# A change to a kernel

A Trainium2 kernel in Tile. Each change is traced through the code before it is run; then its result is given, and at the end why.

## The inputs

From the reference program:

~~~python
kernel_name = 'mk_xattn_ffn_d1_seqx_r4_aff8f9'
~~~

The reference program's inputs, by name, type and shape:

~~~text
x: float32 [4, 512, 512]
ctx_1024: float32 [4, 512, 256]
fside_BxSx2_0: float32 [4, 512, 2]
L0_xattn_Wq: float32 [512, 512]
L0_xattn_Wkv: float32 [256, 1024]
L0_xattn_Wout: float32 [512, 512]
L0_xattn_bout: float32 [512]
L0_ffn_w_fc: float32 [2048, 512]
L0_ffn_w_proj: float32 [512, 2048]
~~~

## The kernel

This version passes the check below.

~~~python
import math
from contextlib import ExitStack
import concourse.bass as bass
import concourse.tile as tile
from concourse import mybir
from concourse._compat import with_exitstack
from concourse.masks import make_identity
F32 = mybir.dt.float32
F32R = mybir.dt.float32r
AF = mybir.ActivationFunctionType
ALU = mybir.AluOpType
AX = mybir.AxisListType
P = 128
HD = 16
HP = 32
KS = 4 * HD
HG = 4
EPS_LN = 1e-5
EPS = 1e-6
Q_B = 128.0
ROPE_BASE = 10000.0
TWO_PI_HI = 6.28125
TWO_PI_LO = 2.0 * math.pi - 6.28125
ROUND = 1.5 * 2.0**23
SIN_MAX = 3.1415925
@with_exitstack
def xattn_ffn(
    ctx: ExitStack,
    tc: tile.TileContext,
    x: bass.AP,
    ctxT: bass.AP,
    pos: bass.AP,
    wq: bass.AP,
    wkv: bass.AP,
    wout: bass.AP,
    bout: bass.AP,
    wfcT: bass.AP,
    wprojT: bass.AP,
    out: bass.AP,
):
    nc = tc.nc
    B, S, D = x.shape
    C = ctxT.shape[1]
    F = wfcT.shape[1]
    NT = S // P
    NTT = B * NT
    KD, KC, KF = D // P, C // P, F // P
    NH = D // HD
    NG = NH // HG
    NS = 4
    NU = NT * HG // 2
    LEAD = 12
    FIRST = 10
    NES = 4
    VS = HD + 1
    FB = F // 512
    WARM = 24
    XH = 3
    RATE, RATE_END = 1.3, 1.1
    UB = 5
    PSUM = bass.MemoryType.PSUM
    const = ctx.enter_context(tc.tile_pool(name="const", bufs=1))
    big = ctx.enter_context(tc.tile_pool(name="big", bufs=1))
    small = ctx.enter_context(tc.tile_pool(name="small", bufs=4))
    dram = ctx.enter_context(tc.tile_pool(name="dram", bufs=1, space=bass.MemoryType.DRAM))
    x_sb = big.tile([P, NTT, D], F32, name="x_sb")
    wq_sb = big.tile([P, KD, D], F32, name="wq_sb", tag="w0")
    wkv_sb = big.tile([P, KC, 2 * D], F32, name="wkv_sb", tag="w1")
    wout_sb = big.tile([P, KD, D], F32, name="wout_sb")
    bout_sb = const.tile([P, D], F32, name="bout_sb")
    wfc_d = dram.tile([D, F], F32, name="wfc_d")
    wproj_d = dram.tile([F, D], F32, name="wproj_d")
    q_st, k_st = {}, {}
    q_d = [dram.tile([4 * D, S], F32, name=f"q_d{b}") for b in range(B)]
    k_d = [dram.tile([4 * D, S], F32, name=f"k_d{b}") for b in range(B)]
    av_d = [dram.tile([NG * P, S], F32, name=f"av_d{b}") for b in range(B)]
    rden_d = [dram.tile([NH, S], F32, name=f"rden_d{b}") for b in range(B)]
    trig_d = dram.tile([2, B, 2, HD // 2, S], F32, name="trig_d")
    attn = ExitStack()
    apool = attn.enter_context(tc.tile_pool(name="apool", bufs=2))
    ps_s = attn.enter_context(tc.tile_pool(name="ps_s", bufs=3, space=PSUM))
    ps_v = attn.enter_context(tc.tile_pool(name="ps_v", bufs=1, space=PSUM))
    ps_t = attn.enter_context(tc.tile_pool(name="ps_t", bufs=1, space=PSUM))
    ordered = {
        mybir.EngineType.PE,
        mybir.EngineType.DVE,
        mybir.EngineType.Activation,
        mybir.EngineType.SP,
        mybir.EngineType.Pool,
    }
    order = tc.manual_schedule(engines=ordered)
    order.__enter__()
    def load_x(b, t0=0, n=NT):
        nc.sync.dma_start(
            x_sb[:, b * NT + t0 : b * NT + t0 + n, :],
            x[b, t0 * P : (t0 + n) * P, :].rearrange("(t p) d -> p t d", p=P),
        )
    ctx_tiles = {}
    def load_ctx(b):
        ctx_tiles[b] = apool.tile([P, KC, S], F32, name=f"c_sb{b}", tag="c_sb", bufs=1)
        nc.sync.dma_start(ctx_tiles[b], ctxT[b].rearrange("(k p) s -> p k s", p=P))
    def load_columns(dst, w, c0, c1):
        nc.sync.dma_start(dst[:, :, c0:c1], w[:, c0:c1].rearrange("(k p) n -> p k n", p=P))
    NC = HD // 2
    W0 = S // NC
    first_sb = apool.tile([P, D], F32, name="first_sb", tag="low", bufs=1)
    pick = first_sb[:, 0 : 2 * P].rearrange("p (n m) -> p n m", n=2)
    by_chunk, by_row = first_sb[:, 2 * P : 2 * P + NC], first_sb[:, 2 * P + NC : 2 * P + 3 * NC]
    trig_sb = apool.tile([P, 4, B, W0], F32, name="trig_sb", tag="es", bufs=NES)
    def load_pos(queue, b):
        queue.dma_start(
            trig_sb[:, 0, b, :],
            pos[b]
            .rearrange("a (c w) -> (a c) w", c=NC)
            .unsqueeze(0)
            .to_broadcast([P // 2 // NC, 2 * NC, W0]),
        )
    for b in range(B):
        load_pos(nc.scalar, b)
    for t in range(NT):
        load_x(0, t, 1)
    load_ctx(0)
    load_columns(wkv_sb, wkv, 0, P)
    load_columns(wq_sb, wq, 0, P)
    load_columns(wkv_sb, wkv, P, D)
    load_columns(wq_sb, wq, P, D)
    load_columns(wkv_sb, wkv, D, 2 * D)
    load_x(1)
    ones = const.tile([P, P], F32, name="ones")
    nc.gpsimd.memset(ones, 1.0)
    ident = const.tile([P, P], F32, name="ident")
    make_identity(nc, ident)
    mhalf = const.tile([P, NT], F32, name="mhalf")
    nc.gpsimd.memset(mhalf, -0.5)
    row = apool.tile([P, P], F32, name="row", tag="avs", bufs=1)
    r4 = row.rearrange("p (n i c) -> p n i c", n=2, i=4)
    for i in range(4):
        nc.gpsimd.memset(r4[:, :, i, :], ROPE_BASE ** (-i / 4.0))
    col = const.tile([P, 2], F32, name="col")
    nc.gpsimd.memset(col[0 : P // 2, 1:2], math.pi / 2)
    nc.gpsimd.memset(col[P // 2 : P, 1:2], 0.0)
    nc.vector.tensor_tensor(row, row, ident, ALU.mult)
    nc.vector.tensor_reduce(col[:, 0:1], row, AX.X, ALU.add)
    nc.vector.tensor_reduce(by_chunk, ident.rearrange("p (x c) -> p c x", c=NC), AX.X, ALU.add)
    nc.vector.tensor_reduce(by_row, ident.rearrange("p (x c) -> p x c", c=NC), AX.X, ALU.add)
    for n, e, sign in ((0, 0, 1.0), (0, 1, 1.0), (1, 0, -1.0), (1, 1, 1.0)):
        nc.vector.tensor_scalar(
            pick[:, n, :].rearrange("p (h e f) -> p e h f", e=2, f=NC)[:, e],
            by_row[:, n * NC : (n + 1) * NC].unsqueeze(1).to_broadcast([P, P // HD, NC]),
            sign,
            None,
            ALU.mult,
        )
    mparts = []
    for i in range(2):
        mp = apool.tile([P, NT, P], F32, name=f"mparts{i}", tag=f"mparts{i}", bufs=1)
        nc.gpsimd.memset(mp, 0.0)
        mparts.append(mp)
    sel_col = const.tile([P, 2], F32, name="sel_col")
    sel = const.tile([P, 2, P], F32R, name="sel")
    def make_sel():
        nc.vector.tensor_reduce(
            sel_col,
            ident.rearrange("p (h c) -> p h c", h=2)[:, :, 0:4].rearrange(
                "p h (l r) -> p r h l", r=2
            ),
            AX.XY,
            ALU.add,
        )
        for r in range(2):
            nc.vector.tensor_scalar(sel[:, r, :], ones, sel_col[:, r : r + 1], None, ALU.mult)
    VW = NH * VS + HD
    va = []
    for i in range(2):
        va_i = big.tile([P, NT, VW], F32, name=f"va{i}", tag=f"va{i}")
        nc.gpsimd.memset(va_i, 1.0)
        va.append(va_i)
    def rstd(var, scale, eps, n, name):
        r = small.tile([P, n], F32, name=name, tag=f"rstd{n}")
        if prologue[0]:
            nc.vector.tensor_scalar(r, var, eps, None, ALU.add)
            nc.gpsimd.tensor_tensor(r, r, mhalf[:, :n], ALU.pow)
            return r
        nc.gpsimd.tensor_scalar(r, var, scale, eps, ALU.mult, ALU.add)
        nc.gpsimd.tensor_tensor(r, r, mhalf[:, :n], ALU.pow)
        return r
    trig = big.tile([P, 2, 2, S], F32, name="trig", tag="w5")
    def angles(ang, at, turns):
        e = nc.vector
        e.tensor_scalar(ang, at, col[:, 0:1], col[:, 1:2], ALU.mult, ALU.add)
        e.tensor_scalar(turns, ang, 0.5 / math.pi, ROUND, ALU.mult, ALU.add)
        e.tensor_scalar(turns, turns, ROUND, None, ALU.subtract)
        for part in (TWO_PI_HI, TWO_PI_LO):
            e.scalar_tensor_tensor(ang, turns, -part, ang, ALU.mult, ALU.add)
        e.tensor_scalar(ang, ang, SIN_MAX, -SIN_MAX, ALU.min, ALU.max)
    def first_trig():
        at, ang, turns, sines = (trig_sb[:, n, 0, :] for n in range(4))
        angles(ang, at, turns)
        nc.scalar.activation(sines, ang, AF.Sin)
        wide = apool.tile([P, S], F32, name="wide", tag="sl")
        nc.vector.tensor_tensor(
            wide.rearrange("p (c w) -> p c w", c=NC),
            sines.unsqueeze(1).to_broadcast([P, NC, W0]),
            by_chunk.unsqueeze(2).to_broadcast([P, NC, W0]),
            ALU.mult,
        )
        tp = ps_s.tile([P, 2, S], F32, name="trig_p", tag="s")
        for n in range(2):
            product(tp[:, n, :], pick[:, n, :], wide, True, True)
        for n in range(2):
            nc.scalar.copy(trig[:, 0, n, :], tp[:, n, :])
    def trig_tables():
        at, ang, turns, sines = (trig_sb[:, n, 1:B, :] for n in range(4))
        half = P // 2
        angles(ang, at, turns)
        def store():
            nc.scalar.activation(sines, ang, AF.Sin)
            nc.scalar.activation(turns[half:, :], ang[half:, :], AF.Sin, scale=-1.0)
            for n, j, src in ((0, 0, sines), (0, 1, sines), (1, 0, turns), (1, 1, sines)):
                nc.sync.dma_start(
                    trig_d[n, 1:B, j].rearrange("b r (c w) -> (r c) b w", w=W0),
                    src[n * half : (n + 1) * half, :],
                )
        return store
    def load_trig(b):
        for n in range(2):
            nc.sync.dma_start(
                trig[:, b % 2, n, :],
                trig_d[n, b]
                .rearrange("j r t -> (j r) t")
                .unsqueeze(0)
                .to_broadcast([P // HD, HD, S]),
            )
    later = {}, {}
    def put_off(k, f, end=0):
        later[end].setdefault(k, []).append(f)
    def run(k, end=0):
        for f in later[end].pop(k, []):
            f()
    def bank(name, spare=False):
        if spare:
            return ps_v.tile([P, S], F32, name=name, tag="v")
        if prologue[0]:
            return ps_s.tile([P, 2, S], F32, name=name, tag="s")[:, 0, :]
        return ps_t.tile([P, S], F32, name=name, tag="t")
    prologue = [True]
    norms = {}
    def norm1(b, t):
        if t == 0:
            norms[b] = [small.tile([P, NT, 2], F32, name=f"mv1_{b}", tag="mv1")]
        mv = norms[b][0]
        st = small.tile([P, 6], F32, name=f"st1_{b}_{t}", tag="st1")
        nc.vector.bn_stats(st, x_sb[:, b * NT + t, :])
        nc.vector.bn_aggr(mv[:, t, :], st)
        if t == NT - 1:
            norms[b].append(rstd(mv[:, :, 1], 1.0, EPS_LN, NT, f"r1_{b}"))
    xh, xT = {}, {}
    def normed(b, t):
        tt = b * NT + t
        mv, r = norms[b]
        tag, bufs = ("oth", 2) if (b, t) == (0, XH) else ("xh", XH)
        xh[b, t] = apool.tile([P, D], F32, name=f"xh{tt}", tag=tag, bufs=bufs)
        nc.vector.tensor_scalar(
            xh[b, t], x_sb[:, tt, :], mv[:, t, 0:1], r[:, t : t + 1], ALU.subtract, ALU.mult
        )
    def add_bias(b, t):
        nc.gpsimd.tensor_tensor(
            x_sb[:, b * NT + t, :], x_sb[:, b * NT + t, :], bout_sb, ALU.add
        )
    def product(p, w, x, start, stop):
        for j in range(P // HP):
            nc.tensor.matmul(
                p[j * HP : (j + 1) * HP, :],
                w[:, j * HP : (j + 1) * HP],
                x,
                start=start,
                stop=stop,
            )
    class Chore:
        def __init__(self, name, steps, step, post, cost=1.0, ready=0):
            self.name, self.steps, self.step, self.post = name, steps, step, post
            self.cost, self.ready, self.done = cost, ready, 0
            self.spare = False
        def go(self):
            if self.done == 0:
                self.p = bank(self.name, self.spare)
            self.step(self.p, self.done)
            self.done += 1
            return self.done == self.steps
    def tokens(b, t, ready=0):
        def step(tp, _):
            if t == 0:
                xT[b] = big.tile([P, KD, S], F32, name=f"xT{b}", tag="w4")
            for k in range(KD):
                nc.tensor.transpose(
                    tp[:, k * P : (k + 1) * P], xh[b, t][:, k * P : (k + 1) * P], ident
                )
        def post(tp, k):
            put_off(
                k + 1,
                lambda: nc.scalar.copy(
                    xT[b][:, :, t * P : (t + 1) * P], tp.rearrange("p (k n) -> p k n", k=KD)
                ),
            )
            if b > 0 and t + XH < NT:
                put_off(k + 1, lambda: normed(b, t + XH), 1)
        return Chore(f"xtp{b}_{t}", 1, step, post, 0.7, ready)
    stored = set()
    SWAP = [(p // HD) * HD + (p + HD // 2) % HD for p in range(32)]
    def heads(b, n, what):
        name = f"{what}{b}_{n}"
        steps = KD if what == "q" else KC
        def step(p, k):
            src, w = (xT[b], wq_sb) if what == "q" else (ctx_tiles[b], wkv_sb)
            product(p, w[:, k, n * P : (n + 1) * P], src[:, k, :], k == 0, k == steps - 1)
        def post(p, k):
            e = nc.gpsimd
            rot = apool.tile([P, S], F32, name=f"rot_{name}", tag="rot")
            oth = apool.tile([P, S], F32, name=f"oth_{name}", tag="oth")
            tags, bufs = (("xh", "xh"), XH) if name == "k0_1" else (("sh", "sl"), 2)
            high = apool.tile([P, S], F32R, name=f"sh_{name}", tag=tags[0], bufs=bufs)
            low = apool.tile([P, S], F32, name=f"sl_{name}", tag=tags[1], bufs=bufs)
            dst = (q_d if what == "q" else k_d)[b][n * 4 * P : (n + 1) * 4 * P, :]
            rows = dst.rearrange("(p k) s -> k p s", k=4)
            def swap():
                nc.vector.stream_shuffle(oth, rot, SWAP)
                e.tensor_tensor(oth, oth, trig[:, b % 2, 1, :], ALU.mult)
                e.tensor_tensor(rot, rot, trig[:, b % 2, 0, :], ALU.mult)
                e.tensor_tensor(rot, rot, oth, ALU.add)
                e.tensor_copy(high, rot)
                e.tensor_tensor(low, rot, high.bitcast(F32), ALU.subtract)
            def store(part, blocks):
                for i in blocks:
                    nc.sync.dma_start(rows[i], part)
                if part is not high_f:
                    stored.add((b, n, what))
            high_f = high.bitcast(F32)
            hs, ls = PARTS[what]
            put_off(k + 1, lambda: nc.scalar.copy(rot, p))
            put_off(k + 1, swap, 1)
            put_off(k + 4, lambda: store(high_f, hs), 1)
            put_off(k + 5, lambda: store(low, ls), 1)
        return Chore(f"{what}p{name}", steps, step, post)
    PARTS = {"q": ((0, 2), (1, 3)), "k": ((0, 1), (2, 3))}
    def first_heads(what, p):
        keys = what == "k"
        rot = apool.tile([P, S], F32, name=f"rot_{what}", tag="rot")
        oth = apool.tile([P, S], F32, name=f"oth_{what}", tag="oth")
        high = apool.tile([P, S], F32R, name=f"sh_{what}", tag="sh")
        low = apool.tile([P, S], F32, name=f"sl_{what}", tag="sl")
        e = nc.vector
        nc.scalar.copy(rot, p)
        e.tensor_tensor(low, p, trig[:, 0, 0, :], ALU.mult)
        e.stream_shuffle(oth, rot, SWAP)
        e.tensor_tensor(oth, oth, trig[:, 0, 1, :], ALU.mult)
        e.tensor_tensor(rot, low, oth, ALU.add)
        if keys:
            nc.scalar.copy(high, rot)
        else:
            e.tensor_copy(high, rot)
        (nc.gpsimd if keys else e).tensor_tensor(low, rot, high.bitcast(F32), ALU.subtract)
        return high.bitcast(F32), low
    def first_stacks(what, high, low):
        keys = what == "k"
        st = big.tile([P, 2, S], F32R, name=f"{what}_st0", tag=f"{what}_st0")
        (k_st if keys else q_st)[0] = st
        for r in range(2):
            for queue, part, ks in ((nc.sync, high, 0), (nc.scalar, low, 1)):
                for k in PARTS[what][ks]:
                    queue.dma_start(
                        st.bitcast(F32)[k:P:4, r, :], part[r * HP : (r + 1) * HP, :]
                    )
    def second_stacks():
        for what in "kq":
            rows = (q_d if what == "q" else k_d)[0][4 * 2 * HP : 4 * 4 * HP, :].rearrange(
                "(p k) s -> k p s", k=4
            )
            for part, ks in zip(parts[what], PARTS[what]):
                for k in ks:
                    nc.sync.dma_start(rows[k], part[2 * HP : 4 * HP, :])
        load_stacks(1)
    def values(b, t):
        def step(p, k):
            product(
                p,
                ctx_tiles[b][:, k, t * P : (t + 1) * P],
                wkv_sb[:, k, D : 2 * D],
                k == 0,
                k == KC - 1,
            )
        def post(p, k):
            put_off(
                k + 1,
                lambda: nc.scalar.copy(
                    va[b % 2][:, t, 0 : NH * VS].rearrange("p (h d) -> p h d", d=VS)[:, :, 0:HD],
                    p.rearrange("p (h d) -> p h d", d=HD),
                ),
            )
        return Chore(f"vp{b}_{t}", KC, step, post)
    def load_stacks(i):
        b, g = divmod(i, NG)
        r0 = g * HG * KS
        for n, st, d in (("k", k_st, k_d), ("q", q_st, q_d)):
            st[i] = big.tile([P, 2, S], F32R, name=f"{n}_st{i}", tag=f"{n}_st{i % NS}")
            nc.sync.dma_start(
                st[i].bitcast(F32),
                d[b][r0 : r0 + HG * KS, :].rearrange("(r p) s -> p r s", p=P),
            )
    half_rows = [slice(h * KS, (h + 1) * KS) for h in range(2)]
    mx = {}
    mrows = {}
    def logits(i, u):
        t, r = divmod(u, 2)
        lp = ps_s.tile([P, 2, S], F32, name=f"lp{i}_{u}", tag="s")
        for h, rows in enumerate(half_rows):
            nc.tensor.matmul(
                lp[:, h, :],
                q_st[i][rows, r, t * P : (t + 1) * P],
                k_st[i][rows, r, :],
                start=True,
                stop=True,
            )
        return lp
    def maxima(i, u, lp):
        t, r = divmod(u, 2)
        if u == 0:
            mx[i] = small.tile([P, NT, 2, 2], F32, name=f"mx{i}", tag="mx")
        nc.vector.tensor_reduce(mx[i][:, t, :, r], lp, AX.X, ALU.max, negate=True)
        if u == NU - 1:
            mp = mparts[i % 2].rearrange("p t (h c) -> p t h c", h=2)
            high = mp[:, :, :, 0:2]
            nc.vector.tensor_copy(high.bitcast(F32R), mx[i])
            nc.vector.tensor_tensor(
                mp[:, :, :, 2:4].bitcast(F32R), mx[i], high, ALU.subtract
            )
    def place_maxima(i):
        def step(tp, _):
            for t in range(NT):
                nc.tensor.transpose(tp[:, t * P : (t + 1) * P], mparts[i % 2][:, t, :], ident)
        def post(tp, k):
            mrows[i] = apool.tile([P, S], F32R, name=f"mrows{i}", tag="mrows")
            put_off(k + 1, lambda: nc.scalar.copy(mrows[i], tp))
        return Chore(f"mtp{i}", 1, step, post, 0.7)
    def exponentials(i, u):
        c, r = divmod(u, 2)
        sp = ps_s.tile([P, 2, S], F32, name=f"sp{i}_{u}", tag="s")
        for h, rows in enumerate(half_rows):
            nc.tensor.matmul(
                sp[:, h, :],
                k_st[i][rows, r, c * P : (c + 1) * P],
                q_st[i][rows, r, :],
                start=True,
                stop=False,
            )
        for h, rows in enumerate(half_rows):
            nc.tensor.matmul(
                sp[:, h, :], sel[rows, r, :], mrows[i][rows, :], start=False, stop=True
            )
        es = apool.tile([P, 2, S], F32, name=f"es{i}_{u}", tag="es", bufs=NES)
        nc.scalar.activation(es, sp, AF.Exp, scale=1.0 / math.sqrt(HD))
        return es
    def weigh(i, c, es, av):
        b, g = divmod(i, NG)
        for r in range(2):
            for h in range(2):
                j = 2 * r + h
                v0 = (g * HG + j) * VS
                nc.tensor.matmul(
                    av[j * HP : (j + 1) * HP, :],
                    va[b % 2][:, c, v0 : v0 + HP],
                    es[r][:, h, :],
                    start=c == 0,
                    stop=c == NT - 1,
                )
    aT = {}
    def attended(i, av, k):
        b, g = divmod(i, NG)
        n = g // 2
        avs = apool.tile([P, S], F32, name=f"avs{i}", tag="avs", bufs=1)
        nc.scalar.copy(avs, av)
        nc.sync.dma_start(av_d[b][g * P : (g + 1) * P, :], avs)
        if g == 0:
            aT[b] = big.tile([P, KD, S], F32, name=f"aT{b}", tag="aT", bufs=2)
        if g % 2 == 0:
            return
        rows = av_d[b][n * 2 * P : (n + 1) * 2 * P, :].rearrange("(h r) s -> h r s", r=HP)
        W = 2 * HG * S // P
        den = small.tile([P, W], F32, name=f"den{i}", tag="den", bufs=2)
        rec = rden_d[b][n * 2 * HG : (n + 1) * 2 * HG, :]
        def fetch():
            nc.sync.dma_start(den, rows[:, HD, :].rearrange("h (q w) -> h q w", w=W))
            nc.sync.dma_start(aT[b][:, n, :], rows[:, 0:HD, :])
        def invert():
            nc.vector.reciprocal(den, den)
            nc.sync.dma_start(rec.rearrange("h (q w) -> (h q) w", w=W), den)
        def spread():
            rb = big.tile([P, S], F32, name=f"rb{i}", tag="rb")
            nc.sync.dma_start(rb, rec.unsqueeze(1).to_broadcast([2 * HG, HD, S]))
            nc.gpsimd.tensor_tensor(aT[b][:, n, :], aT[b][:, n, :], rb, ALU.mult)
        put_off(k + 2, fetch, 1)
        put_off(k + 6, invert, 1)
        put_off(k + 7, spread, 1)
    def projected(b, t, ready=0):
        def step(p, k):
            product(
                p,
                aT[b][:, k, t * P : (t + 1) * P],
                wout_sb[:, k, :],
                k == 0,
                k == KD - 1,
            )
        tt = b * NT + t
        def post(p, k):
            put_off(
                k + 1, lambda: nc.vector.tensor_tensor(x_sb[:, tt, :], p, x_sb[:, tt, :], ALU.add)
            )
        return Chore(f"op{b}_{t}", KD, step, post, 1.0, ready)
    NW = F // P
    wsums = const.tile([P, 2 * NW], F32, name="wsums")
    gam_fc = const.tile([P, 3], F32, name="gam_fc")
    gam_pr = const.tile([P, 3], F32, name="gam_pr")
    def chunk(c):
        if c < NW:
            k, n = divmod(c, FB)
            rows, cols = slice(k * P, (k + 1) * P), slice(n * 512, (n + 1) * 512)
            return wfcT[rows, cols], wfc_d[rows, cols], gam_fc
        rows = slice((c - NW) * P, (c - NW + 1) * P)
        return wprojT[rows, :], wproj_d[rows, :], gam_pr
    def sum_chunk(c, k):
        w = apool.tile([P, D], F32, name=f"wm{c}", tag="wch", bufs=4)
        nc.sync.dma_start(w, chunk(c)[0])
        put_off(
            k + 4,
            lambda: nc.vector.tensor_reduce(
                wsums[:, c : c + 1], w, AX.X, ALU.add, apply_absolute_value=True
            ),
            1,
        )
    def sign_chunk(c, k):
        w = apool.tile([P, D], F32, name=f"ws{c}", tag="wch", bufs=4)
        src, dst, gam = chunk(c)
        nc.sync.dma_start(w, src)
        low = apool.tile([P, D], F32, name=f"low{c}", tag="low", bufs=1)
        def signs():
            nc.vector.scalar_tensor_tensor(w, w, gam[:, 1:2], low, ALU.is_gt, ALU.subtract)
        put_off(k + 2, lambda: nc.gpsimd.tensor_scalar(low, w, gam[:, 2:3], None, ALU.is_lt), 1)
        put_off(k + 5, signs, 1)
        put_off(k + 6, lambda: nc.sync.dma_start(dst, w), 1)
    def mean_abs(layer, gam):
        total = small.tile([P, 1], F32, name=f"total{layer}", tag="total")
        nc.vector.tensor_reduce(
            total, wsums[:, layer * NW : (layer + 1) * NW], AX.X, ALU.add
        )
        def step(gp, _):
            nc.tensor.matmul(gp[:, 0:1], ones, total, start=True, stop=True)
        def post(gp, k):
            def f():
                nc.vector.tensor_scalar(gam[:, 0:1], gp[:, 0:1], 1.0 / (F * D), None, ALU.mult)
                nc.vector.tensor_scalar(gam[:, 1:2], gam[:, 0:1], EPS, 0.5, ALU.add, ALU.mult)
                nc.vector.tensor_scalar(gam[:, 2:3], gam[:, 1:2], -1.0, None, ALU.mult)
            put_off(k + 1, f)
        return Chore(f"gp{layer}", 1, step, post, 0.3)
    wproj_sb = {}
    def load_second(i):
        for n in "kq":
            f = len(wproj_sb)
            w = big.tile([P, 2, D], F32R, name=f"wproj{f}", tag=f"{n}_st{i % NS}")
            nc.sync.dma_start(
                w.bitcast(F32),
                wproj_d[f * P : (f + 2) * P, :].rearrange("(k p) n -> p k n", p=P),
            )
            for k in range(2):
                wproj_sb[f + k] = w[:, k, :]
    mv1, f1, dT = {}, {}, {}
    def stats(i):
        st = small.tile([P, 6], F32, name=f"st2_{i}", tag="st2")
        mv1[i] = small.tile([P, 2], F32, name=f"mv2_{i}", tag="mv2")
        nc.vector.bn_stats(st, x_sb[:, i, :])
        nc.vector.bn_aggr(mv1[i], st)
        f1[i] = rstd(mv1[i][:, 1:2], 1.0 + EPS, EPS * EPS_LN, 1, f"r_a{i}")
    def prepare(i, pool, tag, bufs=2):
        d = pool.tile([P, D], F32, name=f"d{i}", tag=tag, bufs=bufs)
        nc.vector.tensor_scalar(
            d, x_sb[:, i, :], mv1[i][:, 0:1], f1[i], ALU.subtract, ALU.mult
        )
        return d
    def first_T(i, d, tp):
        b, t = divmod(i, NT)
        if t == 0:
            dT[b] = (
                big.tile([P, KD, S], F32R, name=f"dTh{b}", tag="aT", bufs=2),
                big.tile([P, KD, S], F32R, name=f"dTl{b}", tag=f"va{b % 2}"),
            )
        for k in range(KD):
            nc.tensor.transpose(tp[:, k, :], d[:, k * P : (k + 1) * P], ident)
        def split():
            high, low = (x[:, :, t * P : (t + 1) * P] for x in dT[b])
            nc.scalar.copy(high, tp)
            nc.vector.tensor_tensor(low, tp, high.bitcast(F32), ALU.subtract)
        return split
    def first_chore(t, ready):
        split = []
        def step(p, _):
            split.append(first_T(t, first_d.pop(t), p.rearrange("p (k n) -> p k n", k=KD)))
        return Chore(f"tp_d{t}", 1, step, lambda p, k: put_off(k + 1, split[0]), 0.7, ready)
    n_groups = B * NG
    n_units = n_groups * NU
    k0 = 0
    p = bank("warm")
    for n in range(WARM):
        product(p[:, 0:P], ones, ones, True, True)
    first_trig()
    for t in range(NT):
        norm1(0, t)
    for t in range(NT):
        normed(0, t)
    store_tables = trig_tables()
    make_sel()
    for t in range(NT):
        c = tokens(0, t)
        c.go()
        c.post(c.p, k0)
        k0 += 1
        run(k0)
    parts = {}
    for n in range(2):
        for what in "kq":
            c = heads(0, n, what)
            while not c.go():
                pass
            if n == 0:
                parts[what] = first_heads(what, c.p)
                if what == "q":
                    first_stacks("k", *parts["k"])
                continue
            c.post(c.p, k0)
            k0 += 1
            run(k0)
            if what == "k":
                first_stacks("q", *parts["q"])
            run(k0, 1)
    second_stacks()
    store_tables()
    nc.scalar.activation(
        small.tile([P, 1], F32, name="exp_1", tag="exp_1"), ones[:, 0:1], AF.Exp
    )
    stored.update((0, 0, what) for what in "kq")
    c = values(0, 0)
    while not c.go():
        pass
    c.post(c.p, k0)
    prologue[0] = False
    lps = {}
    fill = [values(0, t) for t in range(1, NT)] + [heads(0, 2, "k")]
    for c in fill[::2]:
        c.spare = True
    for n in range(FIRST + 1):
        k0 += 1
        run(k0)
        if n < FIRST:
            lps[n] = logits(*divmod(n, NU))
        if n > 0:
            maxima(*divmod(n - 1, NU), lps.pop(n - 1))
        run(k0, 1)
        if fill and n > 0:
            if fill[0].go():
                fill[0].post(fill[0].p, k0)
                fill.pop(0)
        if n == NU + 1:
            c = place_maxima(0)
            c.go()
            c.post(c.p, k0)
    assert not fill
    for i in (2, 3):
        load_stacks(i)
    k0 += 1
    for d in later:
        for k in sorted(d):
            d.setdefault(max(k - k0, 0), []).extend(d.pop(k))
    stream = []
    done = FIRST
    for s in range(n_units):
        stream.append(("s", s))
        lead = LEAD + 1 if s < n_units - 3 * NU else LEAD + 3
        for _ in range(2):
            if done < min(s + lead, n_units):
                stream.append(("l", done))
                done += 1
    bursts = [stream[j : j + 3] for j in range(0, len(stream), 3)]
    burst_of = {x: k for k, burst in enumerate(bursts) for x in burst}
    def when(i, u=0):
        return burst_of["s", i * NU + u]
    def prepared(b, ready):
        yield [tokens(b, t, ready) for t in range(NT)] + [
            heads(b, n, w) for n in range(2) for w in "kq"
        ] + [values(b, t) for t in range(NT)]
        yield [heads(b, 2, w) for w in "kq"]
        yield [heads(b, 3, w) for w in "kq"]
    def projections(b):
        return [projected(b, t, when((b + 1) * NG + 2, 4)) for t in range(NT)]
    queue = [heads(0, n, w) for n, w in ((2, "q"), (3, "k"), (3, "q"))]
    queue += sum(prepared(1, when(2)), [])
    a, c2, c3 = prepared(2, when(NG))
    op = projections(0)
    queue += a + op[:2] + c2 + op[2:] + c3
    a, c2, c3 = prepared(3, when(2 * NG))
    queue += a + projections(1) + c2 + c3
    n_prep = len(queue)
    queue += projections(2)
    queue += [first_chore(t, when(n_groups - 2, 2 * t + 1) + 1) for t in range(NT)]
    n_queue = len(queue)
    loads_behind = {
        f"kpk{b}_3": lambda b=b: (load_ctx(b + 1), load_trig(b + 1)) for b in range(B - 1)
    }
    loads_at = {
        (2, 0): lambda: nc.sync.dma_start(bout_sb, bout.to_broadcast([P, D])),
        (3, 0): lambda: nc.sync.dma_start(wout_sb, wout.rearrange("(k p) n -> p k n", p=P)),
        (4, 0): lambda: load_x(2),
        (8, 0): lambda: load_x(3),
    }
    wanted = []
    urgent = []
    due = []
    av, es, first_d = {}, {}, {}
    open_chore = None
    credit = 0.0
    for k, burst in enumerate(bursts):
        run(k)
        for kind, s in burst:
            i, u = divmod(s, NU)
            if kind == "l":
                lp = logits(i, u)
                maxima(i, u, lp)
                if u == NU - 1:
                    urgent.append((k + 1, place_maxima(i)))
                continue
            b, g = divmod(i, NG)
            if u == 6 and 4 <= i + 3 < n_groups:
                wanted.append(i + 3)
            while wanted and {(wanted[0] // NG, wanted[0] % NG // 2, w) for w in "kq"} <= stored:
                load_stacks(wanted.pop(0))
            if (i, u) in loads_at:
                loads_at[i, u]()
            if u % 2 == 0 and (b == 0 and g == 0 or b < 2 and g == 5):
                norm1(b + 1 + (g > 0), u // 2)
            if u % 2 == 0 and u // 2 < XH and (b == 0 and g == 1 or b < 2 and g == 7):
                normed(b + 1 + (g > 1), u // 2)
            if g == 5 and u % 2 == 0:
                add_bias(b, u // 2)
            if u in (2, 6):
                c = 2 * i + u // 4
                if c < 2 * NW:
                    sum_chunk(c, k)
                c -= 18
                if 0 <= c < 2 * NW:
                    sign_chunk(c, k)
            if u == 6 and i in (8, 16):
                urgent.append((k, mean_abs(i // 8 - 1, (gam_fc, gam_pr)[i // 8 - 1])))
            if b == B - 1:
                if g >= NG - NS and u == NU - 1:
                    load_second(i)
                if g == 4 and u == 0:
                    wfc_sb = []
                    for n, tag in enumerate(("w0", "w1", "w4", "w5")):
                        wfc_sb.append(big.tile([P, F], F32R, name=f"wfc{n}", tag=tag))
                        nc.sync.dma_start(wfc_sb[n].bitcast(F32), wfc_d[n * P : (n + 1) * P, :])
                if g == 5 and u < NT:
                    stats(u)
                if g == 6 and u % 2 == 0:
                    first_d[u // 2] = prepare(u // 2, apool, "xh", XH)
            es[u] = exponentials(i, u)
            if u % 2:
                due.append((k + 1, i, u // 2, (es[u - 1], es[u])))
        run(k, 1)
        while due and due[0][0] <= k:
            _, j, c, e = due.pop(0)
            if c == 0:
                av[j] = ps_v.tile([P, S], F32, name=f"av{j}", tag="v")
            weigh(j, c, e, av[j])
            if c == NT - 1:
                put_off(k + 1, lambda j=j, k=k: attended(j, av.pop(j), k + 1))
        credit = min(credit + (RATE if n_queue - len(queue) < n_prep else RATE_END), 3.0)
        used_bank = False
        next_urgent = urgent[0][0] if urgent else 10**6
        g_next = min(
            (burst_of["l", j * NU + NU - 1] + 1
             for j in range(n_groups)
             if ("l", j * NU + NU - 1) in burst_of and burst_of["l", j * NU + NU - 1] + 1 >= k),
            default=10**6,
        )
        next_urgent = min(next_urgent, g_next)
        while True:
            if open_chore is None:
                if urgent and urgent[0][0] <= k:
                    if used_bank:
                        break
                    open_chore = urgent.pop(0)[1]
                    open_chore.urgent = True
                elif queue and queue[0].ready <= k and not used_bank and credit >= queue[0].cost:
                    c = queue[0]
                    if next_urgent <= k or c.steps > 2.2 * (next_urgent - k):
                        break
                    open_chore = queue.pop(0)
                    open_chore.urgent = False
                else:
                    break
            left = open_chore.steps - open_chore.done
            must = open_chore.urgent or next_urgent - k <= 1
            if not must and credit < open_chore.cost:
                break
            credit -= open_chore.cost
            if open_chore.go():
                if open_chore.name in loads_behind:
                    put_off(k + 1, loads_behind[open_chore.name], 1)
                open_chore.post(open_chore.p, k)
                open_chore = None
                used_bank = True
    assert not queue and not urgent and open_chore is None, (len(queue), len(urgent))
    for _, j, c, e in due:
        weigh(j, c, e, av[j])
    left = sorted(later[0].keys() | later[1].keys())
    attended(n_groups - 1, av.pop(n_groups - 1), left[-1])
    for k in left:
        run(k)
        run(k, 1)
    nc.scalar.activation(small.tile([P, 1], F32, name="gelu_1", tag="gelu_1"), ones[:, 0:1], AF.Gelu)
    left = sorted(later[1])
    run(left[0], 1)
    order.__exit__(None, None, None)
    attn.close()
    fpool = ctx.enter_context(tc.tile_pool(name="fpool", bufs=2))
    ps_h = ctx.enter_context(tc.tile_pool(name="ps_h", bufs=2, space=PSUM))
    ps_o = ctx.enter_context(tc.tile_pool(name="ps_o", bufs=1, space=PSUM))
    ps_x = ctx.enter_context(tc.tile_pool(name="ps_x", bufs=1, space=PSUM))
    ps_m = ctx.enter_context(tc.tile_pool(name="ps_m", bufs=1, space=PSUM))
    ones_r = fpool.tile([P, P], F32R, name="ones_r", bufs=1)
    wsum = fpool.tile([P, D], F32, name="wsum", bufs=1)
    hid, parts, acc, fin, outs, opre = {}, {}, {}, {}, {}, {}
    def xbank(name):
        return ps_x.tile([P, KD, P], F32, name=name, tag="x")
    def first(b, f):
        hp = ps_h.tile([P, S], F32, name=f"hp{b}_{f}", tag="h")
        for k in range(KD):
            for half in range(2):
                nc.tensor.matmul(
                    hp,
                    wfc_sb[k][:, f * P : (f + 1) * P],
                    dT[b][half][:, k, :],
                    start=half == 0 and k == 0,
                    stop=half == 1 and k == KD - 1,
                )
        hid[b, f] = fpool.tile([P, S], F32, name=f"h{b}_{f}", tag="h", bufs=3)
        nc.scalar.activation(hid[b, f], hp, AF.Gelu, scale=gam_fc[:, 0:1])
    def split(b, f):
        x = hid.pop((b, f))
        high = fpool.tile([P, S], F32R, name=f"hh{b}_{f}", tag="hh", bufs=UB)
        nc.scalar.copy(high, x)
        low = fpool.tile([P, S], F32R, name=f"hl{b}_{f}", tag="hl", bufs=UB)
        if f == 0:
            acc[b] = [
                fpool.tile([P, S], F32, name=f"acc{n}{b}", tag=f"acc{n}") for n in range(2)
            ]
            nc.scalar.activation(acc[b][1], x, AF.Square)
            nc.vector.tensor_tensor(low, x, high.bitcast(F32), ALU.subtract)
            acc[b].append(x)
        else:
            sq = fpool.tile([P, S], F32, name=f"sq{b}_{f}", tag="sq")
            nc.scalar.activation(sq, x, AF.Square)
            old = acc[b].pop() if f == 1 else acc[b][0]
            nc.vector.tensor_tensor(acc[b][0], old, x, ALU.add)
            nc.vector.tensor_tensor(low, x, high.bitcast(F32), ALU.subtract)
            nc.vector.tensor_tensor(acc[b][1], acc[b][1], sq, ALU.add)
        parts[b, f] = (high, low)
    def second(b, f, t):
        if f == 0 and t == 0:
            outs[b] = [
                ps_o.tile([P, D], F32, name=f"fp{b}_{i}", tag=f"o{i}") for i in range(NT)
            ]
        for half in range(2):
            nc.tensor.matmul(
                outs[b][t],
                parts[b, f][half][:, t * P : (t + 1) * P],
                wproj_sb[f],
                start=half == 0 and f == 0,
                stop=half == 1 and f == KF - 1,
            )
    def column_sums():
        p = ps_m.tile([P, D], F32, name="wsp", tag="m")
        for f in range(KF):
            nc.tensor.matmul(p, ones_r, wproj_sb[f], start=f == 0, stop=f == KF - 1)
        nc.scalar.copy(wsum, p)
    def totals(b):
        p = ps_m.tile([P, 2, NT], F32, name=f"tot{b}", tag="m")
        for n in range(2):
            for t in range(NT):
                nc.tensor.matmul(
                    p[:, n, t : t + 1],
                    acc[b][n][:, t * P : (t + 1) * P],
                    ones[:, 0:1],
                    start=True,
                    stop=True,
                )
        m = small.tile([P, 3, NT], F32, name=f"m{b}", tag="m")
        nc.vector.tensor_scalar(m[:, 0, :], p[:, 0, :], -1.0 / F, None, ALU.mult)
        nc.vector.tensor_scalar(m[:, 1, :], p[:, 1, :], 1.0 / F, None, ALU.mult)
        nc.gpsimd.tensor_tensor(m[:, 2, :], m[:, 0, :], m[:, 0, :], ALU.mult)
        nc.gpsimd.tensor_tensor(m[:, 1, :], m[:, 1, :], m[:, 2, :], ALU.subtract)
        nc.gpsimd.tensor_scalar(m[:, 1, :], m[:, 1, :], 0.0, None, ALU.max)
        r = rstd(m[:, 1, :], 1.0, EPS, NT, f"r_b{b}")
        nc.gpsimd.tensor_tensor(r, r, gam4, ALU.mult)
        fin[b] = (m, r)
    def centered(b, t):
        o = fpool.tile([P, D], F32, name=f"o{b}_{t}", tag="o", bufs=4)
        nc.vector.scalar_tensor_tensor(
            o, wsum, fin[b][0][:, 0, t : t + 1], outs[b][t], ALU.mult, ALU.add
        )
        opre[b, t] = o
    def finish(b, t):
        o = opre.pop((b, t))
        nc.vector.scalar_tensor_tensor(
            o, o, fin[b][1][:, t : t + 1], x_sb[:, b * NT + t, :], ALU.mult, ALU.add
        )
        nc.sync.dma_start(out[b, t * P : (t + 1) * P, :], o)
    ordered = {mybir.EngineType.PE, mybir.EngineType.DVE, mybir.EngineType.Activation}
    with tc.manual_schedule(engines=ordered):
        gam4 = small.tile([P, NT], F32, name="gam4", tag="gam4")
        nc.gpsimd.tensor_scalar(gam4, ones[:, 0:NT], gam_pr[:, 0:1], None, ALU.mult)
        steps = [(b, f) for b in range(B) for f in range(KF)]
        todo = list(steps)
        after = {}
        ds = {}
        hold = 0
        def behind(n, f):
            after.setdefault(n, []).append(f)
        for n, s in enumerate(left[1:]):
            behind(2 + n, lambda s=s: run(s, 1))
        for n in range(len(steps) + 4):
            on = n < len(steps)
            if on:
                b, f = steps[n]
                first(b, f)
                split(b, f)
                if f == KF - 1 and b + 1 < B:
                    behind(n + 1, lambda b=b: totals(b))
            if on and b == 0 and 6 <= f < 6 + NT:
                t = f - 6
                p = xbank(f"op{B - 1}_{t}").rearrange("p k n -> p (k n)")
                for k in range(KD):
                    nc.tensor.matmul(
                        p,
                        aT[B - 1][:, k, t * P : (t + 1) * P],
                        wout_sb[:, k, :],
                        start=k == 0,
                        stop=k == KD - 1,
                    )
                i = (B - 1) * NT + t
                nc.vector.tensor_tensor(x_sb[:, i, :], p, x_sb[:, i, :], ALU.add)
            if on and b + 1 < B:
                at = (10, 11, 13, 14) if b == 0 else (6, 9, 12, 14)
                for t in range(NT):
                    i = (b + 1) * NT + t
                    if f == at[t] - 4:
                        stats(i)
                    elif f == at[t] - 2:
                        ds[i] = prepare(i, fpool, "d")
                    elif f == at[t]:
                        first_T(i, ds.pop(i), xbank(f"tp_d{i}"))()
            if n == 3:
                nc.vector.tensor_copy(ones_r, ones)
            if n == 7:
                column_sums()
            count = 0
            while todo and count < 2 and n >= hold:
                sb, sf = todo[0]
                m = sb * KF + sf
                if on and n - m < 2:
                    break
                if sb == B - 1 and sf >= KF - 2:
                    break
                todo.pop(0)
                count += 1
                for t in range(NT):
                    second(sb, sf, t)
                if sf == KF - 1:
                    hold = n + 3
                    for t in range(NT):
                        behind(n, lambda b=sb, t=t: centered(b, t))
                        behind(n + 1 + t, lambda b=sb, t=t: finish(b, t))
                    break
            for x in after.pop(n, []):
                x()
            if not on and len(todo) == 2:
                break
        for n in sorted(after):
            for x in after[n]:
                x()
        for t in range(NT):
            for sb, sf in todo:
                second(sb, sf, t)
            if t == 0:
                totals(B - 1)
            centered(B - 1, t)
            if t > 0:
                finish(B - 1, t - 1)
        finish(B - 1, NT - 1)
def kernel(
    x,
    ctx_1024,
    fside_BxSx2_0,
    L0_xattn_Wq,
    L0_xattn_Wkv,
    L0_xattn_Wout,
    L0_xattn_bout,
    L0_ffn_w_fc,
    L0_ffn_w_proj,
):
    import numpy as np
    import concourse.bacc as bacc
    from concourse.bass_utils import run_bass_kernel_spmd
    D = np.shape(x)[-1]
    def by_pair(w):
        w = np.asarray(w)
        w = w.reshape(w.shape[0], D // HD, 2, 4, 2).transpose(0, 1, 4, 3, 2)
        return w.reshape(w.shape[0], D)
    wkv = np.asarray(L0_xattn_Wkv)
    arrays = {
        "x": np.asarray(x),
        "ctxT": np.asarray(ctx_1024).transpose(0, 2, 1),
        "pos": np.asarray(fside_BxSx2_0).transpose(0, 2, 1),
        "wq": by_pair(L0_xattn_Wq),
        "wkv": np.concatenate([by_pair(wkv[:, :D]), wkv[:, D:]], axis=1),
        "wout": np.asarray(L0_xattn_Wout),
        "bout": np.asarray(L0_xattn_bout).reshape(1, D),
        "wfcT": np.asarray(L0_ffn_w_fc).T,
        "wprojT": np.asarray(L0_ffn_w_proj).T,
    }
    arrays = {f"in_{k}": np.ascontiguousarray(a) for k, a in arrays.items()}
    nc = bacc.Bacc("TRN2", target_bir_lowering=False, num_devices=1)
    args = [
        nc.dram_tensor(k, a.shape, mybir.dt.from_np(a.dtype), kind="ExternalInput").ap()
        for k, a in arrays.items()
    ]
    args.append(nc.dram_tensor("out", np.shape(x), F32, kind="ExternalOutput").ap())
    with tile.TileContext(nc) as tc:
        xattn_ffn(tc, *args)
    r = run_bass_kernel_spmd(nc, [arrays], core_ids=[0])
    return r.results[0]["out"]
~~~

## The check

Each version is built for the chip and then run in the instruction-level simulator with its race detector on. The run must end, and the outputs must be finite and agree with the reference within bounds. A version can fail by a data race, a semaphore race, a deadlock, NaN or inf, wrong values, a read of memory that it has not written, or a refusal by the build. The simulator fills memory that was never written with NaN and refuses most reads of bytes that still belong to an earlier tile. Tile gives a tile its slot at its first write; tiles of one tag take their slots in the order in which the code first writes them, while other ready work may be reordered; a deadlock over slots is found when the kernel is built.

## Change 1, to the kernel above

~~~diff
--- before.py
+++ after.py
@@ -153,20 +153,19 @@
         )
     mparts = []
     for i in range(2):
-        mp = apool.tile([P, NT, P], F32, name=f"mparts{i}", tag=f"mparts{i}", bufs=1)
+        mp = apool.tile([P, P], F32, name=f"mparts{i}", tag=f"mparts{i}", bufs=1)
         nc.gpsimd.memset(mp, 0.0)
         mparts.append(mp)
     sel_col = const.tile([P, 2], F32, name="sel_col")
     sel = const.tile([P, 2, P], F32R, name="sel")
+    mask = const.tile([P, NT], F32, name="mask")
     def make_sel():
-        nc.vector.tensor_reduce(
-            sel_col,
-            ident.rearrange("p (h c) -> p h c", h=2)[:, :, 0:4].rearrange(
-                "p h (l r) -> p r h l", r=2
-            ),
-            AX.XY,
-            ALU.add,
-        )
+        rows = ident.rearrange("p (h c) -> p h c", h=2)[:, :, 0 : 4 * NT]
+        for dst, view in (
+            (sel_col, rows.rearrange("p h (r c) -> p r h c", r=2)),
+            (mask, rows.rearrange("p h (c t) -> p t h c", t=NT)),
+        ):
+            nc.vector.tensor_reduce(dst, view, AX.XY, ALU.add)
         for r in range(2):
             nc.vector.tensor_scalar(sel[:, r, :], ones, sel_col[:, r : r + 1], None, ALU.mult)
     VW = NH * VS + HD
@@ -427,19 +426,27 @@
             mx[i] = small.tile([P, NT, 2, 2], F32, name=f"mx{i}", tag="mx")
         nc.vector.tensor_reduce(mx[i][:, t, :, r], lp, AX.X, ALU.max, negate=True)
         if u == NU - 1:
-            mp = mparts[i % 2].rearrange("p t (h c) -> p t h c", h=2)
-            high = mp[:, :, :, 0:2]
+            mp = mparts[i % 2].rearrange("p (h c) -> p h c", h=2)[:, :, 0 : 4 * NT]
+            high, low = (
+                mp.rearrange("p h (r l t) -> p l t h r", r=2, l=2)[:, n] for n in range(2)
+            )
             nc.vector.tensor_copy(high.bitcast(F32R), mx[i])
-            nc.vector.tensor_tensor(
-                mp[:, :, :, 2:4].bitcast(F32R), mx[i], high, ALU.subtract
-            )
+            nc.vector.tensor_tensor(low.bitcast(F32R), mx[i], high, ALU.subtract)
     def place_maxima(i):
         def step(tp, _):
-            for t in range(NT):
-                nc.tensor.transpose(tp[:, t * P : (t + 1) * P], mparts[i % 2][:, t, :], ident)
+            nc.tensor.transpose(tp[:, 0:P], mparts[i % 2], ident)
         def post(tp, k):
             mrows[i] = apool.tile([P, S], F32R, name=f"mrows{i}", tag="mrows")
-            put_off(k + 1, lambda: nc.scalar.copy(mrows[i], tp))
+            put_off(
+                k + 1,
+                lambda: nc.vector.tensor_tensor(
+                    mrows[i].rearrange("p (t n) -> p t n", t=NT),
+                    tp[:, 0:P].unsqueeze(1).to_broadcast([P, NT, P]),
+                    mask.unsqueeze(2).to_broadcast([P, NT, P]),
+                    ALU.mult,
+                ),
+                1,
+            )
         return Chore(f"mtp{i}", 1, step, post, 0.7)
     def exponentials(i, u):
         c, r = divmod(u, 2)
~~~

### Trace

1. The hunks in order.
 - Setup: `mparts{i}` shrinks from `[P, NT, P]` to `[P, P]`. A new const tile `mask` `[P, NT]` appears. `make_sel` builds `sel_col` and `mask` from 16 columns per half of `ident`.
 - `maxima`: the negated maxima go to columns ordered `(r l t)` in each half.
 - `place_maxima`: one transpose into `tp[:, 0:P]` instead of NT. The ScalarE copy into `mrows[i]` becomes a VectorE multiply by `mask`, put off with `end` 1 instead of 0.

2. Sizes. The chunk code with 512-wide columns needs D = 512, so KD = 4. `tokens` rearranges a `[P, S]` bank into k=4 pieces of P, so S = 512 and NT = 4. Loads reach batch 3, so B = 4. Hence NH = 32, NG = 8, NU = 8, `n_groups` = 32 and `n_units` = 256.

3. Does the selector match the new columns? `rows` is `[P, 2, 16]`. `(r c)` with r=2 gives c=8, so `sel_col[p, r]` is 1 where p%64 lies in 8r..8r+7. `(c t)` with t=4 gives `mask[p, t]` = 1 where p%64 < 16 and p%4 == t. Both views have three free dims, and `AX.XY` reduces h and c, leaving `[P, 2]` and `[P, 4]`. `make_sel()` runs in the prologue before any use of either, so both are written in time.

4. Does `maxima` fill the columns the selector expects? The view `p l t h r` indexed by l gives `[P, 4, 2, 2]` with steps 1, 64, 8. `mx[i]` is `[P, NT, 2, 2]` in order t, h, r, so the shapes agree. Column 64h + 8r + 4l + t holds part l for tile t. The other 96 columns keep the zero memset. Every step is along the partition's row, as dim 0 alone carries partitions.

5. Is the product right? After the transpose, row 64h + 8r + 4l + t holds the values of the 128 queries of tile t. The multiply puts them in column block t and zeros in the other blocks. `sel[rows, r, :]` sums rows 8r..8r+7 of the half: in block t only l = 0 and 1 survive, giving high + low. This equals the old sum, for example h=1, r=1, t=2: rows 64+8+2 and 64+8+4+2.

6. Operand legality. The multiply takes `tp` from PSUM and `mask` from SBUF, and writes SBUF. The Trainium skill's PSUM page allows a VectorE instruction at most one PSUM tensor input, and there is one. Only the 128 columns the transpose wrote are read. The output is F32R as before, and multiplying a rounded part by 1 or 0 keeps it. This closes.

7. Is the single "t" bank still read before its next user writes it? In the stream loop `run(k, 1)` precedes the chore loop, and `used_bank = True` stops a second chore in the same burst. The multiply for a chore of burst k is traced in burst k+1 before any new `go()`. In the `FIRST` loop, `place_maxima(0)` goes at n = 9 and the multiply at n = 10 in `run(k0, 1)`. So `mrows[0]` is written before the first burst.

8. The remaining question: is `mrows[i]` always written before `exponentials(i, 0)` reads it? Within one burst the order is `run(k)`, then the s and l items, then `run(k, 1)`. The write moved from before the items to after them, so it needs one more burst of distance. The chain is: last l unit of group i in burst L, `urgent.append((k + 1, place_maxima(i)))`, chore in L+1, `put_off(k + 1, ..., 1)`, write at the end of L+2. The s item must therefore lie in burst L+3 or later.

9. First trips. `done` starts at 10 and lead is 13. Positions: s0 = 0, l10 = 1, l11 = 2, s1 = 3, l12 = 4, l13 = 5, s2 = 6, l14 = 7, s3 = 8, l15 = 9. From then on s_n is at 2n+2 and l_{n+12} follows it. For group 1, l15 is at 9 (burst 3) and s8 at 18 (burst 6): distance 3, which is enough.

10. Middle trip. l_{8i+7} is at 16i−7 and s_{8i} at 16i+2, nine positions apart, which is always exactly three bursts. An open chore does not delay the urgent one: `must` is true once `next_urgent - k <= 1`, so it is finished in burst L. `mean_abs` enters at s70 (position 142, burst 47), after `place_maxima(9)` ran in burst 46. These groups are in time with no slack.

11. Last trips. For s >= 232 lead is 15.
 - s232 is at 466, with l244 and l245 at 467 and 468.
 - s233 is at 469, with l246 and l247 at 470 and 471.
 - s234 is at 472, with l248 at 473; after that s and l alternate.
 - Group 30: l247 is in burst 157 and s240 is at 484, burst 161, so it is in time.
 - s241 is at 486 and l255 at 487, which exhausts the l items. From there every position is an s: s242 at 488, up to s248 at 494.

12. Group 31 therefore has L = 487 // 3 = 162, while s248, which is (31, 0), lies in burst 494 // 3 = 164. The distance is two. `place_maxima(31)` becomes due at 163 and runs there, and its multiply is put off to 164 with end 1. Burst 164 holds s246, s247, s248. `exponentials(31, 0)` is called in the item loop, and its `mrows[i][rows, :]` is read before `run(k, 1)` issues the write. Under the old `put_off(k + 1, ...)` the copy ran at `run(164)`, ahead of the items.

13. What is met there? `mrows[31]` exists as a name, since `post` made the tile in burst 163, so Python raises no KeyError. No instruction has written the tile when the matmul reads it. Dependencies follow the traced order, so nothing makes the matmul wait for the later multiply. A tile gets its slot at its first write, so the read names bytes that are unwritten for this tile or still belong to `mrows[29]` in the two-slot tag. This is fixed by the traced order, not by a timing chance.

14. Weighing. The layout, selector and mask arithmetic hold, and the bank reuse holds. The fault is the deferral for group 31 alone, certain on every schedule. The forecast is a read of an unwritten tile. A build stop over the slot is the less likely way for the same fault to show.

Verdict before the run: it reads memory that it has not written, or goes out of bounds (chance of passing: 4 in 100).

### Result

The version deadlocked.

~~~text
DeadlockException: Deadlock detected!
Tile d3_5982 (needed by I-5983, InstTensorScalarPtr from kernel.py::590) is waiting for a slot of tag 'xh' of pool 'apool' (bufs=3); all of that tag's slots are held by d0_5908, d1_5942, d2_5958.
Tile tp_d0_6020 (needed by I-6023, InstMatmult from kernel.py::602) is waiting for a slot of tag 't' of pool 'ps_t' (bufs=1); all of that tag's slots are held by mtp31_5979.
If the tiles on a line above must be live at the same time, raise bufs= for their tag or give some of them another tag.
  line 1051, in kernel: with tile.TileContext(nc) as tc:
~~~

## Trying a fix

Step 12 names the line, the trailing `1,` of the multiply's `put_off`, but the message shows a wait cycle. `mtp31` fills the one `t` slot in burst 163; its reader, the VectorE multiply, is traced in `run(164, 1)`. The item s246 of burst 164 traces the VectorE write of `d3` before it. All three `xh` slots hold `d0`, `d1`, `d2`; `d0` is freed only by the transposes into `tp_d0`, traced later in burst 164, and `tp_d0` needs the `t` slot. So `d3` waits for `tp_d0`, that for the multiply, and the multiply for `d3` in VectorE order. The same deferral leaves `mrows[31]` unwritten at `exponentials(31, 0)`. The multiply must precede the items. Raising `bufs` would free slots but leave that read.

~~~diff
--- before.py
+++ after.py
@@ -446,5 +446,4 @@
                     ALU.mult,
                 ),
-                1,
             )
         return Chore(f"mtp{i}", 1, step, post, 0.7)
~~~

With `end` at its default 0, the multiply is traced in `run(164)`, ahead of `d3` and of `exponentials(31, 0)`. It waits only for a transpose of burst 163, so the `t` slot frees, `tp_d0` follows and `d3` gets its slot. This is the place of the old ScalarE copy. Group 0 is still written at n = 10. No tile is added. The remaining risk is a second fault in the mask or column views, which steps 3 to 6 support. Chance of passing: 92 in 100.

The patched version passed the check.

The run confirms that the multiply, traced before the burst's items, breaks the cycle and passes the check; it was not run on a chip. The patch cures the fault and gives up only the later place of the multiply; the single transpose and the mask stay. "It waits only for a transpose of burst 163" is too narrow: its write to `mrows[31]` also needs the slot of `mrows[29]`, whose reads were traced earlier.

## Why change 1 failed

The rule, from code and message: a bank's last reader must not queue behind an instruction that waits, even through another tag's slots, for that bank to be freed. The queue edge comes from `manual_schedule`, which orders DVE. Before the change, `nc.scalar.copy(mrows[i], tp)` ran on ScalarE and was traced ahead of the items, so the bank emptied without waiting for the VectorE write of `d3`. The second rule: dependencies follow traced order, so a write traced after a read cannot supply it; the old `end` of 0 kept that order too.

On a chip. The build stops while the instructions are being ordered, so no program exists and nothing reaches a chip.

The trace in hindsight. Step 7 stopped short, though its sentence is true as trace order: "The multiply ... is traced in burst k+1 before any new `go()`." That checked trace order between users of the bank, but not what stands before the multiply on VectorE or which slots that needs. Step 12 even listed s246 in burst 164, yet never opened `g == 6 and u % 2 == 0`, where `prepare` takes an `xh` slot with `XH` = 3. Nor did it follow `first_chore`, ready from burst 163 but shut out there by `used_bank = True`.

Step 14 then concluded that "the bank reuse holds", which is false for `mtp31` and `tp_d0`. It also called a build stop a less likely way for the same fault to show; it is a separate cycle from the same deferral, met first. The recount of steps 8 to 12 holds: `exponentials(31, 0)` at s248 does read `mrows[31]` before the traced write. That second fault was not reported, and how it would show was not run. The patched version lacks it, since its multiply precedes the items.

To carry over. When a PSUM bank's evacuation moves to another in-order engine or a later point in the burst, list what now stands ahead of it on that engine and follow each slot wait back, to see whether it needs that same bank; do this for the last groups too, where extra work shares the burst.
